# A change to a kernel

A Trainium2 kernel in raw Bass for eight cores. Each change is traced through the code before it is run; then its result is given, and at the end why.

## The inputs

From the reference program:

~~~python
kernel_name = 'mk_adj_resnorm_d2_adj_256_128d64'
~~~

The reference program's inputs, by name, type and shape, before any split over the cores:

~~~text
x: float32 [8, 2048, 256]
adj: int32 [2048, 2048]
L0_gnn_Wq: float32 [256, 256]
L0_gnn_bq: float32 [256]
L0_gnn_Wk: float32 [256, 256]
L0_gnn_bk: float32 [256]
L0_gnn_Wv: float32 [256, 256]
L0_gnn_bv: float32 [256]
L0_gnn_Wo: float32 [256, 256]
L0_gnn_bo: float32 [256]
L0_gnn_gamma: float32 [256]
L0_gnn_beta: float32 [256]
L1_gnn_W: float32 [256, 256]
L1_gnn_a: float32 [4, 128]
~~~

## The kernel

This version passes the check below. Parts that the changes do not touch are left out, as marked.

~~~python
from contextlib import ExitStack
import concourse.bass as bass
from concourse import mybir
ALU = mybir.AluOpType
ACT = mybir.ActivationFunctionType
AX = mybir.AxisListType
F32 = mybir.dt.float32
F16 = mybir.dt.float16
BF16 = mybir.dt.bfloat16
I32 = mybir.dt.int32
CORES = 8
P = 128
N, F = 2048, 256
H, D = 4, 64
CHUNK = 256
NC = N // CHUNK
NT = N // P
GROUP = 512
NG = N // GROUP
GT = GROUP // P
FT = F // P
DV = D + 1
DX = 2 * DV
HALF = N // 2
HT = HALF // P
CLIP = 80.0
EPS = 1e-5
SHIFT0 = 5.84
SHIFT1 = 8.3177661667
STEP = float(2 ** 30)
UNITS = NG * NC * H
PER_G = NC * H
STEPS = NG * NC
CTX_LAG, DEN_LAG, ADD_LAG = 4, 4, 5
PROBS, LOWS = 5, 4
LOW_EVERY = 8
SLOTS = 3
PIECES = 2 * H
PT = NT // 2
DMA = 16
def unit(k):
    return k // PER_G, k % PER_G // H, k % H
def adds_until(k):
    g, c, h = unit(k)
    return g * (PER_G - H) + ((c - 1) * H + h + 1 if c else 0)
def low_by_vector(k):
    return k % LOW_EVERY == LOW_EVERY - 1 or k == UNITS - 1
def lows(k):
    by_vector = sum(low_by_vector(i) for i in range(k + 1))
    return by_vector, k + 1 - by_vector
def piece(p, jt):
    if p < EARLY and jt < PT:
        return p
    h = PASSES[p][0]
    return W_PIECES.index((h, jt // PT, h))
def wide(p, jt):
    if p < H:
        return jt % 2 == 0 or p < EARLY and jt < PT
    return p >= LAST - 1 or jt % 2 == 0 or jt in (5, 11)
def narrow_before(m):
    return sum(not wide(p, jt) for p, jt in SEQ[:m])
def side_jobs():
    jobs = [(("V", 0, 0), 0, 1), (("V", 0, 1), 1, 1)]
# ... lines 64 to 67 left out
    for g in range(1, NG):
# ... lines 69 to 79 left out
        jobs += [(job, PER_G * g + u, n) for job, u, n in sorted(at, key=lambda a: a[1])]
    return jobs
FIRST_JOBS = [("Q", 0, 0), ("K", 0, 0), ("Q", 0, 1), ("K", 0, 1)]
SIDE_JOBS = side_jobs()
DRAIN_JOBS = [("T2", NG - 2, 0), ("T2", NG - 2, 1)]
NORM_JOBS = [("T1", NG - 1, 0), ("T1", NG - 1, 1), ("Wo", NG - 1, 0), ("Wo", NG - 1, 1)]
FILL_JOBS = [("AB", NG - 2, 0), ("Wh", NG - 2, 0), ("Wh", NG - 2, 1), ("AT", NG - 2, 0)]
LAST_JOBS = [("T2", NG - 1, 0), ("T2", NG - 1, 1), ("AB", NG - 1, 0), ("max", 0, 0), ("max", 1, 0),
             ("Wh", NG - 1, 0), ("Wh", NG - 1, 1), ("AT", NG - 1, 0)]
ORDER = FIRST_JOBS + [job for job, _, _ in SIDE_JOBS] + DRAIN_JOBS + NORM_JOBS + FILL_JOBS + LAST_JOBS
JOB = {job: i for i, job in enumerate(ORDER)}
PIECE_AT = {u + i: (job, i, n) for job, u, n in SIDE_JOBS for i in range(n)}
ENDED_AT = {u + n - 1: job for job, u, n in SIDE_JOBS}
SIDE = 6
PASSES = ([(0, 0, HT), (1, 0, HT), (0, HT, HT), (1, HT, HT), (2, 0, HT), (3, 0, HT), (2, HT, HT)] +
          [(H - 1, t, GT) for t in range(HT, NT, GT)])
LAST = len(PASSES) - 1
LOADS = LAST
EARLY = 2
SEQ = ([(p, jt) for p in range(EARLY) for jt in range(PT)] + [(p, jt) for p in range(EARLY) for jt in range(PT, NT)] +
       [(p, jt) for p in range(EARLY, len(PASSES)) for jt in range(NT)])
M_AT = {tile: m for m, tile in enumerate(SEQ)}
SCALE_AT = {M_AT[p, NT - 1] + 4: p for p in range(LAST)}
W_PIECES = [(0, 0, 2), (1, 0, 3), (0, 1, 0), (1, 1, 1), (0, 0, 0), (1, 0, 1), (2, 0, 2), (2, 1, 2), (3, 0, 3), (3, 1, 3)]
BY_VECTOR = (2, 3)
W_HIGH_AT = {19 + 8 * i: 4 + i for i in range(len(W_PIECES) - 4)}
ELU_AT = {(4, 5): 0, (4, 9): 1, (4, 13): 2, (5, 6): 3, (5, 12): 4, (6, 6): 5, (7, 9): 6, (8, 9): 7}
PROJECTED = ("Q", "K", "V")
PROJECTIONS = [job for job in ORDER if job[0] in PROJECTED]
QK = [job for job in PROJECTIONS if job[0] != "V"]
TURNS = [job for job in ORDER if job[0] in ("T1", "T2")]
def build(nc, xT, x, adjT, WqT, WkT, WvT, WoT, bq, bk, bv, bo, gamma, beta, W1, a1, out):
    with ExitStack() as ctx:
        def sb(name, shape, dt):
            return ctx.enter_context(nc.sbuf_tensor(name, shape, dt))
        def sem(name):
            return ctx.enter_context(nc.semaphore(name))
        edge = sb("edge", [P, NT, N], BF16)
        clip_hi = sb("clip_hi", [P, 2, 2, GROUP], BF16)
        adj_in = sb("adj_in", [P, 2, 2, GROUP], I32)
        xt_wh = sb("xt_wh", [P, NT * H * DV], F32)
        xk = sb("xk", [P, 2, GT, F], F32)
        w_t = sb("w_t", [P, 4, FT, F], F32)
# ... lines 123 to 158 left out
        gat_rden = sb("gat_rden", [P, HT], F32)
        sizes = {"q16": 4096, "k16": 4096, "v_hi": NC * H * DV, "v_lo": NC * H * D, "probs": PROBS * 1024, "low": LOWS * 512,
                 "parts": 1024, "ctx": 2048}
        sizes1 = {"w_hi": H * NT * DX // 2, "w_lo": H * NT * DX // 2, "steps": 2 * HALF, "g": 2 * HALF, "n": 2 * HALF,
                  "ctx1": NT * F, "prod_b": PT * DX}
        room = sb("room", [P, max(sum(sizes.values()), sum(sizes1.values()))], F32)
        place = {}
        for layer in (sizes, sizes1):
            at = 0
            for name, size in layer.items():
                place[name] = room[:, at:at + size]
                at += size
        q16 = place["q16"].bitcast(F16).rearrange("p (s k h n) -> p s k h n", s=2, k=2, h=H)
        k16 = place["k16"].bitcast(F16).rearrange("p (c h n) -> p c h n", c=NC, h=H)
        v_hi = place["v_hi"].bitcast(BF16).rearrange("p (c h t d) -> p c h t d", c=NC, h=H, t=2)
        v_lo = place["v_lo"].bitcast(F16).rearrange("p (c h t d) -> p c h t d", c=NC, h=H, t=2)
        probs = place["probs"].rearrange("p (u j n) -> p u j n", u=PROBS, j=2)
        probs_hi = place["probs"].bitcast(BF16).rearrange("p (u j n w) -> p u j n w", u=PROBS, j=2, w=2)[:, :, :, :, 1]
        probs_lo = place["low"].bitcast(F16).rearrange("p (u j n) -> p u j n", u=LOWS, j=2)
        parts = place["parts"].bitcast(F16).rearrange("p (s k n) -> p s k n", s=2, k=2)
        ctx0 = place["ctx"].rearrange("p (s t f) -> p s t f", s=2, t=GT)
        a_all = ctx0[:, 1, 0:2, :].rearrange("p t f -> p (t f)").rearrange("p (h s d) -> p h s d", h=H, s=2)
        wa_prod = ctx0[:, 1, 2:4, :].rearrange("p t (h d) -> p t h d", h=H)
        bv_all = ctx0[:, 1, 0, :].rearrange("p (f n) -> p f n", f=FT)
        x_t = xt_wh[:, 0:NG * FT * GROUP].rearrange("p (g f n) -> p g f n", g=NG, f=FT)
        turned = w_t[:, 1:3, :, :].rearrange("p w t f -> p (w t f)").rearrange("p (f n) -> p f n", f=FT)
        wh = xt_wh[:, :].rearrange("p (t h d) -> p t h d", t=NT, h=H)
        x1_all = xt_wh[:, 0:NT * F].rearrange("p (t f) -> p t f", f=F)
        w_hi = place["w_hi"].bitcast(BF16).rearrange("p (h t d) -> p h t d", h=H, t=NT)
        w_lo = place["w_lo"].bitcast(F16).rearrange("p (h t d) -> p h t d", h=H, t=NT)
        step_bufs = place["steps"].bitcast(BF16).rearrange("p (u n) -> p u n", u=4)
        g_bufs = place["g"].bitcast(BF16).rearrange("p (u n) -> p u n", u=4)
        n_bufs = place["n"].bitcast(BF16).rearrange("p (u n) -> p u n", u=4)
        ctx1 = place["ctx1"].rearrange("p (t f) -> p t f", f=F)
        prod_b = place["prod_b"]
        prod_a = xk[:, :, :, :].rearrange("p s t f -> p (s t f)")[:, 0:PT * DX]
        prod_0 = xt_wh[:, GT * (NG - 2) * H * DV:GT * (NG - 1) * H * DV].rearrange("p (t d) -> p t d", d=DX)
        prods = [b.rearrange("p (t d) -> p t d", d=DX) for b in (prod_a, prod_b)]
        elu_e = w_t[:, :, :, :].rearrange("p w t f -> p (w t f)").rearrange("p (u t d) -> p u t d", u=4, t=HT)
        gat_s = clip_hi[:, :, :, :].rearrange("p s j n -> p (s j n)").bitcast(F32)[:, 0:HT * DV].rearrange(
            "p (t d) -> p t d", d=DV)
        a_bc = adj_in[:, :, :, :].bitcast(F32).rearrange("p s j n -> p s (j n)")
        ps = ctx.enter_context(nc.psum_tensor("ps", [P, 8, 512], F32))
        a_dram = nc.dram_tensor("a_scratch", (NG, H, GROUP), F32, kind="Internal").ap()
        x1_dram = nc.dram_tensor("x1_scratch", (N, F), F32, kind="Internal").ap()
        s_wq = sem("wq_loaded")
        s_wk = sem("wk_loaded")
        s_b = sem("qkv_biases_loaded")
        s_wv = sem("wv_loaded")
        s_wl = sem("other_weights_loaded")
        s_xt = [sem(f"xt_loaded{g}") for g in range(NG)]
        s_xk = [sem(f"x_loaded{i}") for i in range(2)]
        s_adj = [sem(f"adj_loaded{i}") for i in range(2)]
        s_setup = sem("pool_setup")
        s_const = sem("consts_set")
        s_edge = sem("edge_made")
        s_ch = sem("clip_hi_made")
        s_s0 = sem("scores_filled")
        s_cl = sem("scores_clipped")
        s_e0 = sem("probs_made")
        s_lo_v = sem("probs_low_by_vector")
        s_lo_p = sem("probs_low_by_pool")
        s_o0 = sem("ctx_filled")
        s_rd = sem("rden_made")
        s_sc = sem("ctx_scaled")
        s_add = sem("ctx_added")
        s_fill = sem("side_filled")
        s_rs = sem("resid_made")
        s_hi = sem("projection_high_made")
        s_qkl = sem("qk_low_made")
        s_vl = sem("v_low_made")
        s_kst = [sem(f"k_stacked{p}") for p in range(FT)]
        s_qst = [sem(f"q_stacked{p}") for p in range(FT)]
        s_bv = sem("bv_on_all_columns")
        s_bias = sem("biases_made")
        s_wa = sem("wa_made")
        s_tt = sem("turned_copied")
        s_beta = sem("beta_added")
        s_mv = sem("means_and_variances")
        s_nst = sem("norm_factor_steps")
        s_lnf = sem("first_norm_factors")
        s_ln1 = sem("first_norm_applied")
        s_gam = sem("gamma_applied")
        s_z = sem("residual_added")
        s_ln2 = sem("second_norm_factors")
        s_x1 = sem("x1_made")
        s_x1s = sem("x1_stored")
        s_ab = sem("ab_copied")
        s_ar = sem("a_rows_made")
        s_as = sem("a_rows_stored")
        s_whc = sem("wh_copied")
        s_wh1 = sem("wh_ones_set")
        s_gv = sem("gat_vector")
        s_xy = sem("gat_exps")
        s_ge = sem("early_gat_vector")
# ... lines 254 to 275 left out
        def bank_of(job):
            return SIDE + JOB[job] % 2
        def copies_until(kind, g):
            return TURNS.index((kind, g, 1)) + 1
        def x1_t(g):
            if g == NG - 1:
                return turned
            return xt_wh[:, (2048, 3072, 3120)[g]:][:, 0:FT * GROUP].rearrange("p (f n) -> p f n", f=FT)
        def used(job):
            kind, g, i = job
            if kind in ("Q", "K"):
                return s_qkl, QK.index(job) + 1
            return {"V": (s_vl, 2 * g + i + 1), "bias": (s_bias, 1),
                    "T1": (s_tt, TURNS.index(job) + 1 if job in TURNS else 0),
                    "T2": (s_tt, TURNS.index(job) + 1 if job in TURNS else 0),
                    "Wo": (s_rs, 2 * g + i + 1), "Wh": (s_whc, 2 * g + i + 1),
                    "AB": (s_ab, g + 1), "AT": (s_ar, g + 1), "max": (s_gv, 2 * g + 2),
                    "early max": (s_ge, 2 * g + 2)}[kind]
        def prod(r):
            return prod_0 if r < EARLY else prods[r % 2]
        def piece_tiles(r):
            h, kh, place_h = W_PIECES[r]
            return slice(PT * kh, PT * kh + PT), h, place_h
        block = ctx.enter_context(nc.Block())
        @block.sync
        def _(sp):
            def load_adj(s):
                g, c = divmod(s, NC)
                if s >= 2:
                    sp.wait_ge(s_edge, s - 1)
                src = adjT[c * CHUNK:(c + 1) * CHUNK, g * GROUP:(g + 1) * GROUP].rearrange("(j p) n -> p j n", p=P)
                sp.dma_start(adj_in[:, s % 2, :, :], src).then_inc(s_adj[s % 2], DMA)
            def load_xt(g):
                src = xT[:, g * GROUP:(g + 1) * GROUP].rearrange("(f p) n -> p f n", p=P)
                sp.dma_start(x_t[:, g, :, :], src).then_inc(s_xt[g], DMA)
            def load_x(g):
                if g >= 2:
                    sp.wait_ge(s_x1s, DMA * (g - 1))
                    sp.wait_ge(s_fill, JOB["T2", g - 2, 1] + 1)
                src = x[g * GROUP:(g + 1) * GROUP, :].rearrange("(t p) f -> p t f", p=P)
                sp.dma_start(xk[:, g % 2, :, :], src).then_inc(s_xk[g % 2], DMA)
            def stack_k(tg, p):
                sp.wait_ge(s_qkl, QK.index(("K", tg, p)) + 1)
                for e in range(2):
                    for k in range(2):
                        sp.dma_start(k16[D * k:D * k + D, 2 * tg:2 * tg + 2, 2 * p + e, :],
                                     parts[D * e:D * e + D, 1, k, :].rearrange("p (c n) -> p c n", c=2)
                                     ).then_inc(s_kst[p], DMA)
            def stack_q(g, p):
                sp.wait_ge(s_qkl, QK.index(("Q", g, p)) + 1)
                if g >= 2:
                    sp.wait_ge(s_s0, PER_G * (g - 1))
                for e in range(2):
                    for k in range(2):
                        sp.dma_start(q16[D * k:D * k + D, g % 2, :, 2 * p + e, :],
                                     parts[D * e:D * e + D, 0, :, :]).then_inc(s_qst[p], DMA)
            def store_a(g):
                sp.wait_ge(s_ar, g + 1)
                sp.dma_start(a_dram[g].rearrange("h (t n) -> (h t) n", t=GT), a_rows[:, :]).then_inc(s_as, DMA)
            def store_x1(g):
                sp.wait_ge(s_x1, g + 1)
                dst = x1_dram[g * GROUP:(g + 1) * GROUP, :].rearrange("(t p) f -> p t f", p=P)
                sp.dma_start(dst, xk[:, g % 2, :, :]).then_inc(s_x1s, DMA)
            sp.dma_start(w_t[:, 0, :, :], WqT.rearrange("(t p) f -> p t f", p=P)).then_inc(s_wq, DMA)
# ... lines 340 to 346 left out
            def load_later(s):
                if s in (0, 1):
                    load_xt(2 + s)
                if s == 2:
                    sp.dma_start(w_t[:, 3, :, :], WoT.rearrange("(t p) f -> p t f", p=P)).then_inc(s_wl, DMA)
                    sp.dma_start(w1[:, :, :], W1.rearrange("(t p) f -> p t f", p=P)).then_inc(s_wl, DMA)
                    sp.dma_start(a_all, a1.rearrange("h (s d) -> h s d", s=2).partition_broadcast(P)).then_inc(s_wl, DMA)
                if s == 3:
                    for t, v in ((gamma_all, gamma), (beta_all, beta), (bias_all, bo)):
                        sp.dma_start(t[:, :], v.partition_broadcast(P)).then_inc(s_wl, DMA)
                if s in (4, 6):
                    load_x(s // 2 - 2)
# ... lines 359 to 376 left out
            def load_a(i):
                h, t0, _ = PASSES[i]
                half = t0 // HT
                if i >= 2:
                    sp.wait_ge(s_st, M_AT[i - 2, NT - 1] + 1)
                src = a_dram[2 * half:2 * half + 2, h, :].partition_broadcast(P)
                sp.dma_start(a_bc[:, i % 2, :].rearrange("p (g n) -> p g n", g=2), src).then_inc(s_abc[i % 2], DMA)
            store_x1(NG - 2)
            sp.wait_ge(s_edge, STEPS)
            sp.wait_ge(s_as, DMA * 2)
            for i in range(EARLY):
# ... lines 388 to 408 left out
        def _(pool):
            nc.gpsimd.memset(consts[:, 0:1], SHIFT0).then_inc(s_setup, 1)
            nc.gpsimd.memset(consts[:, 1:2], SHIFT1).then_inc(s_setup, 1)
            nc.gpsimd.memset(consts[:, 2:3], -CLIP).then_inc(s_setup, 1)
            nc.gpsimd.memset(v_hi[:, :, :, :, D:DV].rearrange("p c h t d -> p (c h t) d"), 1.0).then_inc(s_setup, 1)
            nc.gpsimd.memset(ident[:, :], 0.0).then_inc(s_setup, 1)
            nc.gpsimd.memset(ones[:, :], 1.0).then_inc(s_setup, 1)
# ... lines 416 to 419 left out
            def low0(k):
                pool.wait_ge(s_e0, k + 1)
                if k >= LOWS:
                    pool.wait_ge(s_o0, k - LOWS + 1)
                nc.gpsimd.tensor_tensor(probs_lo[:, k % LOWS, :, :], probs[:, k % PROBS, :, :], probs_hi[:, k % PROBS, :, :],
                                        ALU.subtract).then_inc(s_lo_p, 1)
            def add_to_x(g, row, i):
                two = slice(2 * i, 2 * i + 2)
                return nc.gpsimd.tensor_tensor(xk[:, g % 2, two, :], xk[:, g % 2, two, :],
                                               row[:, :].unsqueeze(1).to_broadcast([P, 2, F]), ALU.add)
            def add_beta(g, i):
                pool.wait_ge(s_rs, 2 * g + i + 1)
                add_to_x(g, beta_all, i).then_inc(s_beta, 1)
            def norm_out(g, part, i):
                z = ctx0[:, g % 2, 2 * i:2 * i + 2, :]
                if part == 0:
                    pool.wait_ge(s_ln1, 2 * g + i + 1)
                    nc.gpsimd.tensor_tensor(z, z, gamma_all[:, :].unsqueeze(1).to_broadcast([P, 2, F]),
                                            ALU.mult).then_inc(s_gam, 1)
                else:
                    pool.wait_ge(s_gam, 2 * g + i + 1)
                    pool.wait_ge(s_beta, 2 * g + i + 1)
                    nc.gpsimd.tensor_tensor(z, z, xk[:, g % 2, 2 * i:2 * i + 2, :], ALU.add).then_inc(s_z, 1)
            norms = 0
            def norm_factors(n, ready, at=0):
                nonlocal norms
                norms += 1
                of = slice(at, at + n)
                pool.wait_ge(s_mv, norms)
                nc.gpsimd.tensor_scalar(var[:, of], mv[:, of, 1], EPS, 1.0, ALU.add, ALU.mult).then_inc(s_nst, 1)
                nc.gpsimd.tensor_scalar(neg_mean[:, of], mv[:, of, 0], -1.0, 1.0, ALU.mult, ALU.mult).then_inc(s_nst, 1)
                pool.wait_ge(s_nst, 3 * norms)
                nc.gpsimd.tensor_tensor(rstd[:, of], var[:, of], neg_half[:, of], ALU.pow).then_inc(s_nst, 1)
                pool.wait_ge(s_nst, 3 * norms + 1)
                nc.gpsimd.tensor_tensor(shift[:, of], neg_mean[:, of], rstd[:, of], ALU.mult).then_inc(ready, 1)
            def ones_of_wh(g):
                pool.wait_ge(s_fill, JOB["Wh", g, 0] + 1)
                nc.gpsimd.memset(wh[:, GT * g:GT * g + GT, :, D:DV].rearrange("p t h d -> p (t h) d"),
                                 1.0).then_inc(s_wh1, 1)
# ... lines 459 to 488 left out
            def products_low(r):
                tiles, _, place_h = piece_tiles(r)
                pool.wait_ge(s_wh, r + 1)
                nc.gpsimd.tensor_tensor(w_lo[:, place_h, tiles, :], prod(r), w_hi[:, place_h, tiles, :],
                                        ALU.subtract).then_inc(s_wlo, 1)
            pool.wait_ge(s_xy0, 2)
            nc.gpsimd.tensor_scalar(gat_y0[:, :, :], gat_y0[:, :, :], -1.0, 0.0, ALU.mult, ALU.add).then_inc(s_y0, 1)
# ... lines 496 to 519 left out
            def fill(job):
                if JOB[job] >= 2:
                    pe.wait_ge(*used(ORDER[JOB[job] - 2]))
                return ps[:, bank_of(job), :]
# ... lines 524 to 539 left out
            def bias(job):
                o = fill(job)
                pe.wait_ge(s_wl, DMA * 6)
                pe.wait_ge(s_bv, 1)
                for f in range(FT):
                    last = nc.tensor.matmul(o[:, 0:F], bv_all[:, f, :], w_t[:, 3, f, :],
                                            start=(f == 0), stop=(f == FT - 1))
                last.then_inc(s_fill, 1)
            def turn(job):
                kind, g, f = job
                o = fill(job)
                if f == 0 and kind == "T1":
                    pe.wait_ge(s_const, 1)
                    pe.wait_ge(s_add, adds_until(PER_G * (g + 1) - 1))
                elif f == 0:
                    pe.wait_ge(s_x1, g + 1)
                src = (ctx0 if kind == "T1" else xk)[:, g % 2, :, :]
                for t in range(GT):
                    last = nc.tensor.transpose(o[:, t * P:t * P + P], src[:, t, f * P:f * P + P], ident[:, :])
                last.then_inc(s_fill, 1)
# ... lines 560 to 577 left out
            def node_scores(job, i, n):
                g = job[1]
                o = fill(job) if i == 0 else ps[:, bank_of(job), :]
                pe.wait_ge(s_tt, copies_until("T2", g))
                pe.wait_ge(s_wa, 1)
                for t in range(GT * i // n, GT * (i + 1) // n):
                    for f in range(FT):
                        last = nc.tensor.matmul(o[:, t * 2 * H:(t + 1) * 2 * H], x1_t(g)[:, f, t * P:t * P + P],
                                                wa[:, f, :, :], start=(f == 0), stop=(f == FT - 1))
                if i == n - 1:
                    last.then_inc(s_fill, 1)
            def rows_of_a(job):
                o = fill(job)
                pe.wait_ge(s_ab, job[1] + 1)
                nc.tensor.transpose(o[0:H * GT, 0:P], a_group[:, :], ident[:, :]).then_inc(s_fill, 1)
            def maximum(job):
                o = fill(job)
                ready = s_gv if job[0] == "max" else s_ge
                if job[1] == 0:
                    pe.wait_ge(ready, 1)
                    nc.tensor.transpose(o[0:H, 0:P], gat_max[:, :], ident[:, :]).then_inc(s_fill, 1)
                else:
                    pe.wait_ge(ready, 3)
                    nc.tensor.matmul(o[:, 0:H], ones[0:H, :], gat_diag[:, :], start=True,
                                     stop=True).then_inc(s_fill, 1)
            def side(job, i=0, n=1):
                kind = job[0]
                if kind in ("Wo", "Wh"):
                    by_tokens(job, i, n)
                elif kind in PROJECTED:
                    project(job, i, n)
                elif kind == "AB":
                    node_scores(job, i, n)
                else:
                    {"bias": bias, "T1": turn, "T2": turn, "AT": rows_of_a,
                     "max": maximum, "early max": maximum}[kind](job)
# ... lines 614 to 718 left out
        def _(act):
            def filled(job):
                act.wait_ge(s_fill, JOB[job] + 1)
                return ps[:, bank_of(job), :]
            def high(job):
                kind, g, i = job
# ... lines 725 to 735 left out
            def copy_turned(job):
                o = filled(job)
                dst = turned if job[0] == "T1" else x1_t(job[1])
                nc.scalar.activation(dst[:, job[2], :], o, ACT.Copy).then_inc(s_tt, 1)
            def copy_wh(job):
                kind, g, i = job
                o = filled(job)
                nc.scalar.activation(wh[:, GT * g + 2 * i:GT * g + 2 * i + 2, :, 0:D],
                                     o.rearrange("p (t h d) -> p t h d", t=2, h=H), ACT.Copy).then_inc(s_whc, 1)
            def copy_a(job):
                o = filled(job)
                if job[1] >= 1:
                    act.wait_ge(s_as, DMA * job[1])
                nc.scalar.activation(a_rows[:, :], o[0:H * GT, 0:P], ACT.Copy).then_inc(s_ar, 1)
            def side(job):
                use = {"Q": high, "K": high, "V": high, "T1": copy_turned, "T2": copy_turned, "Wh": copy_wh,
                       "AT": copy_a}.get(job[0])
                if use:
                    use(job)
            def exp0(k):
                act.wait_ge(s_cl, k + 1)
                nc.scalar.activation(probs[:, k % PROBS, :, :], probs[:, k % PROBS, :, :], ACT.Exp, scale=0.125,
                                     bias=consts[:, 0:1]).then_inc(s_e0, 1)
            def apply_norm(g, second, t):
                act.wait_ge(s_ln2 if second else s_lnf, g + 1)
                z = ctx0[:, g % 2, t, :]
                return nc.scalar.activation(xk[:, g % 2, t, :] if second else z, z, ACT.Identity,
                                            scale=rstd[:, t:t + 1], bias=shift[:, t:t + 1])
            def post(g, u):
                if u in (19, 20):
                    i = u - 19
                    apply_norm(g, False, 2 * i)
                    apply_norm(g, False, 2 * i + 1).then_inc(s_ln1, 1)
                if u in (31, 32):
                    i = u - 31
                    apply_norm(g, True, 2 * i)
                    last = apply_norm(g, True, 2 * i + 1)
                    if i == 1:
                        last.then_inc(s_x1, 1)
            def scale0(k):
# ... lines 776 to 782 left out
                for t in range(GT):
                    o = ps[:, 4 + k % 2, t * DV:t * DV + D]
                    last = nc.scalar.activation(o if c else ctx0[:, g % 2, t, h * D:h * D + D], o, ACT.Copy,
                                                scale=rden[:, k % 4, t:t + 1])
                last.then_inc(s_sc, 1)
            act.dma_start(w_t[:, 1, :, :], WkT.rearrange("(t p) f -> p t f", p=P)).then_inc(s_wk, DMA)
            for k, v in enumerate((bq, bk, bv)):
                act.dma_start(b_qkv[:, k, :], v).then_inc(s_b, DMA)
            act.dma_start(x_t[:, 1, :, :], xT[:, GROUP:2 * GROUP].rearrange("(f p) n -> p f n", p=P)).then_inc(s_xt[1], DMA)
            act.wait_ge(s_setup, 6)
            act.wait_ge(s_b, 3 * DMA)
# ... lines 794 to 816 left out
            def w_high(r):
                tiles, _, place_h = piece_tiles(r)
                act.wait_ge(s_pr, 2 * r + 2)
                if r >= EARLY and place_h >= H - EARLY:
                    act.wait_ge(s_o1, EARLY * PT)
                nc.scalar.activation(w_hi[:, place_h, tiles, :], prod(r), ACT.Copy).then_inc(s_wh, 1)
            def step(m):
                p, jt = SEQ[m]
                h, t0, n = PASSES[p]
                i = min(p, LOADS - 1)
                if jt == 0:
                    act.wait_ge(s_abc[i % 2], DMA * (i // 2 + 1))
                if m >= 4:
                    act.wait_ge(s_g, m - 3)
                at = t0 % HT * P
                nc.scalar.activation(step_bufs[:, m % 4, 0:n * P], a_bc[:, i % 2, at:at + n * P], ACT.Relu, scale=STEP,
                                     bias=b_step[:, h, jt:jt + 1]).then_inc(s_st, 1)
            def elu_exp(p):
                h, t0, n = PASSES[p]
                act.wait_ge(s_c1, p + 1)
                if p >= 4:
                    act.wait_ge(s_elu, p - 3)
                nc.scalar.activation(elu_e[:, p % 4, 0:n, :], ctx1[:, t0:t0 + n, h * D:h * D + D],
                                     ACT.Exp).then_inc(s_ee, 1)
            def result(t):
                act.wait_ge(s_ln3, max(t // GT, 1))
                done = nc.scalar.activation(x1_all[:, t, :], ctx1[:, t, :], ACT.Identity,
                                            scale=rstd[:, t % HT:t % HT + 1], bias=shift[:, t % HT:t % HT + 1])
                if t % GT == GT - 1:
                    done.then_inc(s_res, 1)
            def fit(p):
                h = PASSES[p][0]
                act.wait_ge(s_o1, (p + 1) * PT)
                act.wait_ge(s_xy, 5)
                for k0, k1, ns in ((0, 2, SLOTS), (2, 3, HT - 2 * SLOTS)):
                    o = ps[:, 3 * p + k0:3 * p + k1, 0:ns * DX].rearrange("p k (s d) -> p k s d", d=DX)
                    for i in range(2):
                        part = o[:, :, :, i * DV:(i + 1) * DV]
                        last = nc.scalar.activation(part, part, ACT.Copy, scale=gat_fit[:, i, h:h + 1])
                last.then_inc(s_fit, 1)
# ... lines 857 to 879 left out
            side(("Wh", NG - 1, 0))
            side(("Wh", NG - 1, 1))
            act.wait_ge(s_bst, 2)
            step(13)
            step(14)
            w_high(2)
            fit(0)
            step(15)
            w_high(3)
            for m in range(16, len(SEQ)):
                p, jt = SEQ[m]
                step(m)
                if m == 21:
                    side(("AT", NG - 1, 0))
                if m == 18:
                    fit(1)
                if m in W_HIGH_AT:
                    w_high(W_HIGH_AT[m])
                if (p, jt - 1) in ELU_AT:
                    elu_exp(ELU_AT[p, jt - 1])
                if p == LAST - 1 and jt >= NT - GT:
                    result(jt - NT + GT)
            for t in range(GT, 3 * GT):
                result(t)
            elu_exp(LAST)
            for t in range(NT - 2, NT):
                result(t)
        @block.vector
        def _(dve):
            steps = 0
            def did(instruction):
                nonlocal steps
                steps += 1
                return instruction.then_inc(s_dve, 1)
            def settled(but=0):
                dve.wait_ge(s_dve, steps - but)
            def filled(job):
                dve.wait_ge(s_fill, JOB[job] + 1)
                return ps[:, bank_of(job), :]
            def in_turns(a):
                return a.rearrange("p j n -> p n j")
            def make_edge(s):
                g, c = divmod(s, NC)
                dve.wait_ge(s_adj[s % 2], DMA * (s // 2 + 1))
                nc.vector.tensor_scalar(in_turns(edge[:, 2 * c:2 * c + 2, g * GROUP:(g + 1) * GROUP]),
                                        in_turns(adj_in[:, s % 2, :, :]), 0.0, 1.0, ALU.is_equal, ALU.subtract).then_inc(s_edge, 1)
            def low(job):
                kind, g, i = job
                dve.wait_ge(s_hi, PROJECTIONS.index(job) + 1)
                o = ps[:, bank_of(job), :]
                if kind == "V":
                    nc.vector.tensor_tensor(v_lo[:, 2 * g + i, :, :, :], o.rearrange("p (t h d) -> p h t d", t=2, h=H),
                                            v_hi[:, 2 * g + i, :, :, 0:D], ALU.subtract).then_inc(s_vl, 1)
                else:
                    s = "QK".index(kind)
                    nc.vector.scalar_tensor_tensor(out=parts[:, s, 1, :], in0=o, scalar=b_qkv[:, s, i:i + 1],
                                                   in1=parts[:, s, 0, :], op0=ALU.add,
                                                   op1=ALU.subtract).then_inc(s_qkl, 1)
            def finish_bias(job):
                o = filled(job)
                nc.vector.scalar_tensor_tensor(out=bias_all[:, :], in0=o[:, 0:F], scalar=float(NC),
                                               in1=bias_all[:, :], op0=ALU.mult, op1=ALU.add).then_inc(s_bias, 1)
            def make_clip(s):
                g, c = divmod(s, NC)
                dve.wait_ge(s_edge, s + 1)
                nc.vector.tensor_scalar(clip_hi[:, s % 2, :, :], edge[:, 2 * c:2 * c + 2, g * GROUP:(g + 1) * GROUP],
                                        -2 * CLIP, -CLIP, ALU.mult, ALU.add).then_inc(s_ch, 1)
            def make_wa(part):
                s = part // 2
                if part == 0:
                    dve.wait_ge(s_wl, DMA * 6)
                settled()
                for f in range(FT):
                    if part % 2 == 0:
                        last = nc.vector.tensor_tensor(wa_prod[:, f, :, :],
                                                       w1[:, f, :].rearrange("p (h d) -> p h d", h=H),
                                                       a_all[:, :, s, :], ALU.mult)
                    else:
                        last = nc.vector.tensor_reduce(wa[:, f, s, :], wa_prod[:, f, :, :], AX.X, ALU.add)
                if part < 3:
                    did(last)
                else:
                    last.then_inc(s_wa, 1)
                    nc.vector.tensor_copy(bv_all, b_qkv[:, 2, :].unsqueeze(2).to_broadcast([P, FT, P])).then_inc(s_bv, 1)
            def resid(job):
                kind, g, i = job
                o = filled(job)
                dve.wait_ge(s_xk[g % 2], DMA * (g // 2 + 1))
                two = slice(2 * i, 2 * i + 2)
                nc.vector.tensor_tensor(ctx0[:, g % 2, two, :], o.rearrange("p (t f) -> p t f", t=2),
                                        xk[:, g % 2, two, :], ALU.add).then_inc(s_rs, 1)
            def statistics(src, tiles, at=0):
                for i, t in enumerate(tiles):
                    did(nc.vector.bn_stats(stats[:, at + i, :], src[:, t, :]))
            def spread(n, at=0):
                settled()
                for t in range(at, at + n):
                    last = nc.vector.bn_aggr(mv[:, t, :], stats[:, t, :])
                last.then_inc(s_mv, 1)
            def copy_ab(job):
                g = job[1]
                o = filled(job)
                if g >= 1:
                    dve.wait_ge(s_fill, JOB["AT", g - 1, 0] + 1)
                by_part = o[:, 0:GT * 2 * H].rearrange("p (t s h) -> p s h t", s=2, h=H)
                for s in range(2):
                    nc.vector.tensor_copy(ab[:, s, :, GT * g:GT * g + GT], by_part[:, s, :, :])
                nc.vector.tensor_copy(a_group[:, :].rearrange("p (h t) -> p h t", h=H),
                                      by_part[:, 0, :, :]).then_inc(s_ab, 1)
            def greatest(part, kind, ready, tiles):
                if part == 0:
                    dve.wait_ge(s_ab, tiles.stop // GT)
                    nc.vector.tensor_reduce(gat_max[:, :], ab[:, 1, :, tiles], AX.X, ALU.max).then_inc(ready, 1)
                else:
                    o = filled((kind, 0, 0))
                    nc.vector.tensor_reduce(gat_max4[:, :], o[0:H, 0:P], AX.X, ALU.max).then_inc(ready, 1)
                    dve.wait_ge(ready, 2)
                    nc.vector.tensor_scalar(gat_diag[:, :], ident[0:H, 0:H], gat_max4[:, 0:1], None,
                                            ALU.mult).then_inc(ready, 1)
# ... lines 999 to 1016 left out
            def post_last():
# ... lines 1018 to 1029 left out
                for t in range(GT):
                    did(nc.vector.scalar_tensor_tensor(out=z[:, t, :], in0=z[:, t, :], scalar=mv[:, t, 0:1],
                                                       in1=gamma_all[:, :], op0=ALU.subtract, op1=ALU.mult))
                copy_ab(("AB", NG - 2, 0))
                settled()
# ... lines 1035 to 1046 left out
                for t in range(GT):
                    last = nc.vector.tensor_scalar(xk[:, g % 2, t, :], z[:, t, :], mv[:, t, 0:1],
                                                   rstd[:, t:t + 1], ALU.subtract, ALU.mult)
                last.then_inc(s_x1, 1)
            def beside0(k, j):
                g, u = divmod(k, PER_G)
                if g >= 1:
                    post(g - 1, u, j)
                if g >= 2:
                    post(g - 2, PER_G + u, j)
            def clip0(k):
                g, c, h = unit(k)
                dve.wait_ge(s_s0, k + 1)
                if h == 0:
                    dve.wait_ge(s_ch, g * NC + c + 1)
                if k >= PROBS:
                    dve.wait_ge(s_o0, k - PROBS + 1)
                nc.vector.scalar_tensor_tensor(out=probs[:, k % PROBS, :, :], in0=ps[:, 2 * (k % 2):2 * (k % 2) + 2, :],
                                               scalar=-CLIP, in1=clip_hi[:, (g * NC + c) % 2, :, :],
                                               op0=ALU.max, op1=ALU.min).then_inc(s_cl, 1)
            def low0(k):
                dve.wait_ge(s_e0, k + 1)
                if k >= LOWS:
                    dve.wait_ge(s_o0, k - LOWS + 1)
                nc.vector.tensor_tensor(probs_lo[:, k % LOWS, :, :], probs[:, k % PROBS, :, :], probs_hi[:, k % PROBS, :, :],
                                        ALU.subtract).then_inc(s_lo_v, 1)
            def invert0(k):
                dve.wait_ge(s_o0, k + 1)
                if k >= 4:
                    dve.wait_ge(s_sc, k - 3)
                nc.vector.reciprocal(rden[:, k % 4, :], ps[:, 4 + k % 2, D:GT * DV:DV]).then_inc(s_rd, 1)
            def add0(k):
                g, c, h = unit(k)
                dve.wait_ge(s_sc, k + 1)
                if c >= 2:
                    dve.wait_ge(s_add, adds_until(k - H))
                acc = ctx0[:, g % 2, :, h * D:h * D + D]
                o = ps[:, 4 + k % 2, 0:GT * DV].rearrange("p (t d) -> p t d", d=DV)[:, :, 0:D]
                nc.vector.tensor_tensor(acc, o, acc, ALU.add).then_inc(s_add, 1)
            def products(r):
                tiles, h, _ = piece_tiles(r)
                dve.wait_ge(s_wlo, EARLY)
                dve.wait_ge(s_wh1, NG)
                dve.wait_ge(s_whc, 2 * NG)
                dve.wait_ge(s_x1s, DMA * NG)
                dve.wait_ge(s_fill, JOB["T2", NG - 1, 1] + 1)
                for i, f in enumerate((gat_x, gat_y)):
                    nc.vector.tensor_tensor(prod(r)[:, :, i * DV:(i + 1) * DV], wh[:, tiles, h, :],
                                            f[:, h, tiles].unsqueeze(2).to_broadcast([P, PT, DV]),
                                            ALU.mult).then_inc(s_pr, 1)
            def products_low(r):
                tiles, _, place_h = piece_tiles(r)
                dve.wait_ge(s_wh, r + 1)
                nc.vector.tensor_tensor(w_lo[:, place_h, tiles, :], prod(r), w_hi[:, place_h, tiles, :],
                                        ALU.subtract).then_inc(s_wlo, 1)
            def mask1(m):
                p, jt = SEQ[m]
                _, t0, n = PASSES[p]
                made = narrow_before(m)
                there = edge[:, jt, t0 * P:(t0 + n) * P]
                dve.wait_ge(s_st, m + 1)
                if m >= 4:
# ... lines 1109 to 1115 left out
            def scale1(p):
                h, first, n = PASSES[p]
                o = ps[:, 3 * (p % 2):3 * (p % 2) + 3, 0:SLOTS * DX].rearrange("p k (s d) -> p k s d", d=DX)
                full = n // SLOTS
                pieces = ((0, full, SLOTS), (full, full + 1, n - full * SLOTS))
                dve.wait_ge(s_o1, M_AT[p, NT - 1] + 1)
                settled()
                for k0, k1, ns in pieces:
# ... lines 1124 to 1126 left out
                    did(nc.vector.tensor_tensor(gat_s[:, t0:t1, :].rearrange("p (k s) d -> p k s d", s=ns),
                                                o[:, k0:k1, 0:ns, DV:DX],
                                                cb.unsqueeze(3).to_broadcast([P, k1 - k0, ns, DV]), ALU.mult))
                settled()
                for k0, k1, ns in pieces:
                    t0 = k0 * SLOTS
                    gs = gat_s[:, t0:t0 + (k1 - k0) * ns, :].rearrange("p (k s) d -> p k s d", s=ns)
                    did(nc.vector.tensor_tensor(gs, o[:, k0:k1, 0:ns, 0:DV], gs, ALU.add))
                settled()
                did(nc.vector.tensor_scalar(gat_den[:, 0:n], gat_s[:, 0:n, D], 1e-37, None, ALU.max))
                settled()
                did(nc.vector.reciprocal(gat_rden[:, 0:n], gat_den[:, 0:n]))
                settled()
                nc.vector.tensor_tensor(ctx1[:, first:first + n, h * D:h * D + D], gat_s[:, 0:n, 0:D],
                                        gat_rden[:, 0:n].unsqueeze(2).to_broadcast([P, n, D]),
                                        ALU.mult).then_inc(s_c1, 1)
            def elu(p):
                h, t0, n = PASSES[p]
                tiles, cols = slice(t0, t0 + n), slice(h * D, h * D + D)
                e, o = elu_e[:, p % 4, 0:n, :], ctx1[:, tiles, cols]
                if p == 0:
                    dve.wait_ge(s_x1m, 1)
                dve.wait_ge(s_ee, p + 1)
                did(nc.vector.scalar_tensor_tensor(out=e, in0=e, scalar=1.0, in1=x1_all[:, tiles, cols],
                                                   op0=ALU.min, op1=ALU.add))
                settled()
                nc.vector.scalar_tensor_tensor(out=o, in0=o, scalar=0.0, in1=e,
                                               op0=ALU.max, op1=ALU.add).then_inc(s_elu, 1)
            def beside1(m):
                p, jt = SEQ[m]
                if m in SCALE_AT:
                    scale1(SCALE_AT[m])
                if (p, jt) in ELU_AT:
                    elu(ELU_AT[p, jt])
                if (p, jt) in ((LAST - 2, 11), (LAST - 2, 13)):
                    i = jt // 2 - 5
                    dve.wait_ge(s_elu, 6)
                    statistics(ctx1, range(GT * i, GT * i + GT), GT * i)
                if (p, jt) == (LAST - 1, 0):
                    spread(HT)
                if (p, jt) == (LAST, 11):
                    dve.wait_ge(s_elu, LAST)
                    statistics(ctx1, range(2 * GT, 3 * GT))
                if (p, jt) == (LAST, 12):
                    dve.wait_ge(s_ln3, 1)
                    spread(GT)
            make_edge(0)
            make_clip(0)
            dve.wait_ge(s_b, 3 * DMA)
            for job in FIRST_JOBS:
                low(job)
            for k in range(UNITS):
                s = k // H + 1
                beside0(k, 0)
                clip0(k)
                beside0(k, 1)
                if k and low_by_vector(k - 1):
                    low0(k - 1)
                if k >= ADD_LAG and unit(k - ADD_LAG)[1]:
                    add0(k - ADD_LAG)
                if k >= DEN_LAG:
                    invert0(k - DEN_LAG)
                beside0(k, 2)
                if k % H == 1 and s < STEPS:
                    make_edge(s)
                if k % H == 2 and s < STEPS:
                    make_clip(s)
                if ENDED_AT.get(k - 1) in PROJECTIONS:
                    low(ENDED_AT[k - 1])
                if 19 <= k < 23:
                    make_wa(k - 19)
                if k == 27:
                    finish_bias(("bias", 0, 0))
            for k in range(UNITS, UNITS + ADD_LAG):
                add0(k - ADD_LAG)
                if k - DEN_LAG < UNITS:
                    invert0(k - DEN_LAG)
                if k == UNITS:
                    low0(UNITS - 1)
                if k == UNITS + 1:
                    o = filled(("early max", 1, 0))
                    nc.vector.tensor_copy(gat_b0[:, :], o[:, 0:H]).then_inc(s_ge, 1)
                    dve.wait_ge(s_ge, 4)
                    nc.vector.tensor_tensor(gat_nd0[:, :, :], gat_b0[:, :].unsqueeze(2).to_broadcast([P, H, PT]),
                                            ab[:, 1, :, 0:PT], ALU.subtract).then_inc(s_ge, 1)
            early = GT * (NG - 2)
            dve.wait_ge(s_ab, NG - 2)
# ... lines 1214 to 1231 left out
            dve.wait_ge(s_gv, 4)
            top = gat_b[:, :].unsqueeze(2).to_broadcast([P, H, NT])
            nc.vector.tensor_tensor(gat_nd[:, :, :], top, ab[:, 1, :, :], ALU.subtract).then_inc(s_gv, 1)
            nc.vector.tensor_tensor(gat_c[:, :, :], top, ab[:, 0, :, :], ALU.add).then_inc(s_gv, 1)
            nc.vector.tensor_tensor(gat_less[:, :], gat_b0[:, :], gat_b[:, :], ALU.subtract).then_inc(s_gv, 1)
            dve.wait_ge(s_xy, 3)
            did(nc.vector.tensor_scalar(gat_y[:, :, :], gat_y[:, :, :], -1.0, None, ALU.mult))
# ... lines 1239 to 1259 left out
def kernel(x, adj, L0_gnn_Wq, L0_gnn_bq, L0_gnn_Wk, L0_gnn_bk, L0_gnn_Wv, L0_gnn_bv, L0_gnn_Wo, L0_gnn_bo,
# ... lines 1261 to 1264 left out
    def by_partition(v):
        return _np.ascontiguousarray(_np.asarray(v).reshape(FT, P).T)
    def across(w):
        return _np.ascontiguousarray(_np.asarray(w).T)
    x = _np.asarray(x)
    shared = {"adjT": across(adj), "WqT": across(L0_gnn_Wq), "WkT": across(L0_gnn_Wk), "WvT": across(L0_gnn_Wv),
# ... lines 1271 to 1276 left out
    args = [nc.dram_tensor(n, maps[0][n].shape, mybir.dt.from_np(maps[0][n].dtype), kind="ExternalInput").ap()
            for n in names]
    args.append(nc.dram_tensor("out", (N, F), F32, kind="ExternalOutput").ap())
    build(nc, *args)
    r = _run(nc, maps, core_ids=list(range(CORES)))
    return _np.stack([r.results[i]["out"] for i in range(CORES)], axis=0)
~~~

## The check

Each version is built for the chip and then run in the instruction-level simulator with its race detector on. The run must end, and the outputs must be finite and agree with the reference within bounds. A version can fail by a data race, a semaphore race, a deadlock, NaN or inf, wrong values, a read of memory that it has not written, or a refusal by the build. The simulator fills memory that was never written with NaN and refuses most reads of bytes that still belong to an earlier tile.

## Change 1, to the kernel above

~~~diff
--- before.py
+++ after.py
@@ -199,6 +199,7 @@
             "p (t d) -> p t d", d=DV)
         a_bc = adj_in[:, :, :, :].bitcast(F32).rearrange("p s j n -> p s (j n)")
         ps = ctx.enter_context(nc.psum_tensor("ps", [P, 8, 512], F32))
+        one = ps[:, 4, GT * DV:GT * DV + 2]
         a_dram = nc.dram_tensor("a_scratch", (NG, H, GROUP), F32, kind="Internal").ap()
         x1_dram = nc.dram_tensor("x1_scratch", (N, F), F32, kind="Internal").ap()
         s_wq = sem("wq_loaded")
@@ -211,6 +212,7 @@
         s_adj = [sem(f"adj_loaded{i}") for i in range(2)]
         s_setup = sem("pool_setup")
         s_const = sem("consts_set")
+        s_one = sem("one_set")
         s_edge = sem("edge_made")
         s_ch = sem("clip_hi_made")
         s_s0 = sem("scores_filled")
@@ -916,13 +918,13 @@
             def filled(job):
                 dve.wait_ge(s_fill, JOB[job] + 1)
                 return ps[:, bank_of(job), :]
-            def in_turns(a):
-                return a.rearrange("p j n -> p n j")
             def make_edge(s):
                 g, c = divmod(s, NC)
                 dve.wait_ge(s_adj[s % 2], DMA * (s // 2 + 1))
-                nc.vector.tensor_scalar(in_turns(edge[:, 2 * c:2 * c + 2, g * GROUP:(g + 1) * GROUP]),
-                                        in_turns(adj_in[:, s % 2, :, :]), 0.0, 1.0, ALU.is_equal, ALU.subtract).then_inc(s_edge, 1)
+                nc.vector.scalar_tensor_tensor(out=edge[:, 2 * c:2 * c + 2, g * GROUP:(g + 1) * GROUP],
+                                               in0=adj_in[:, s % 2, :, :], scalar=0.0,
+                                               in1=one[:, :].unsqueeze(2).to_broadcast([P, 2, GROUP]),
+                                               op0=ALU.is_equal, op1=ALU.subtract).then_inc(s_edge, 1)
             def low(job):
                 kind, g, i = job
                 dve.wait_ge(s_hi, PROJECTIONS.index(job) + 1)
@@ -1170,6 +1172,8 @@
                 if (p, jt) == (LAST, 12):
                     dve.wait_ge(s_ln3, 1)
                     spread(GT)
+            nc.vector.memset(one, 1.0).then_inc(s_one, 1)
+            dve.wait_ge(s_one, 1)
             make_edge(0)
             make_clip(0)
             dve.wait_ge(s_b, 3 * DMA)
~~~

### Trace

1. The hunks, in order.
 - Hunk 1 names `one = ps[:, 4, GT * DV:GT * DV + 2]`, which is fp32 columns 260 and 261 of PSUM bank 4 on all 128 partitions.
 - Hunk 2 adds the semaphore `s_one`.
 - Hunk 3 drops `in_turns` and turns `make_edge` into a `scalar_tensor_tensor`. It reads `adj_in` and the broadcast `one`, and writes `edge` in (j, n) order.
 - Hunk 4 adds a Vector memset of `one` to 1.0 and a wait before `make_edge(0)`.

2. Arithmetic and shapes. `one` is [P, 2]; `unsqueeze(2)` and the broadcast give [P, 2, 512]. This matches `adj_in[:, s % 2, :, :]` and the slice of `edge`. The value is (adj == 0) - 1: adj 0 gives 0 and adj 1 gives -1, as in the old tensor_scalar. Element order changes on both sides together, so the values are equal.

3. Legality. in0 is int32 in SBUF, in1 is fp32 in PSUM and the output is bf16 in SBUF. Only one tensor input is in PSUM, which the Vector engine permits. The memset writes a 4-byte dtype into PSUM.

4. First read of `one`. The memset increments `s_one` to 1, and `dve.wait_ge(s_one, 1)` stands before `make_edge(0)`. Nobody else increments `s_one`, so read-after-write is ordered here.

5. Does anything overwrite columns 260 and 261 while `make_edge` still needs them? The layer-0 drain accesses shown use columns 0 to 259: `t * DV:t * DV + D`, `D:GT * DV:DV` and `0:GT * DV`. A context matmul with start clears written bits over the bank but leaves data alone. Layer 1 uses `0:SLOTS * DX` = 390 columns of banks 3 to 5 for odd passes, which does cover 260. The last `make_edge(31)` is at k = 121, and masks come after k = 127 on the in-order Vector queue. The sums consume those masks, so the bytes survive by layout and by that dependency (the body of sums1 is left out).

6. Bytes aside, who else uses bank 4? Even units k use `ps[:, 4 + k % 2, ...]`: PE fills it (context0, left out), Vector inverts, ACT scales and Vector adds. The Trainium skill's PSUM page says that two engines on one bank and quadrant at once collide even at disjoint columns, reads against reads included. So each `make_edge` must be ordered against PE and ACT in bank 4.

7. Trip k = 1: `make_edge(1)`. Unit 0's context trails the scores by `CTX_LAG` = 4, and no earlier context used its bank. Scores of unit 4 reuse banks 0 and 1, while clips only for units 0 and 1 have been issued. Whether context 0 follows them is in left-out lines; this trip is not decisive.

8. Trip k = 5. Before it, k = 4 ran `invert0(0)`, raising `s_rd` to 1, which frees ACT to run `scale0(0)`: it reads bank 4 with `o = ps[:, 4 + k % 2, ...]`. At k = 5 Vector does `clip0(5)`, skips `add0(0)` because unit 0 has c = 0, does `invert0(1)` without a wait on `s_sc` since k < 4, and then `make_edge(2)` reads bank 4 for 1024 elements. No printed Vector wait before it covers `s_sc` >= 1. ACT's read of bank 4 and this read are unordered.

9. Middle trip k = 9. `add0(4)` waits `s_sc` >= 5, so the scaling of unit 4 is finished before `make_edge(3)`. ACT is therefore closed here. PE is not: `add0(4)` hands bank 4 to unit 6, whose clip was issued at trip 6, and scores of unit 10 need only clip 8, already issued. The latest wait of Vector on PE's context is `s_o0` >= 6 in `invert0(5)`, covering units 0 to 5. Context 6 writes bank 4 and signals `s_o0` = 7, which Vector awaits only at k = 10. So PE writes bank 4 while `make_edge(3)` reads it. Could PE wait on `s_edge` 4? Clips carry that dependency only for later units, so it does not hold unit 6.

10. Last trip k = 121: `add0(116)` frees bank 4, `invert0(117)` gives `s_o0` >= 118, and `make_edge(31)` runs beside context 118. The same opening recurs in each step with k % 4 == 1 from k = 9 to k = 121.

11. Deadlock: the removed code carried no wait, and the added wait follows its own memset on the same queue. `s_edge` counts stay at 32. Nothing stalls.

12. Weighing: values, operands and semaphores hold. The fault is the shared bank: `make_edge` reads bank 4 against ACT's scaling from k = 5 and against PE's context writes from k = 9, with no wait between. The bytes are disjoint, so only a bank-level check reports it. The forecast is a PSUM bank conflict.

Verdict before the run: it fails with a data race (chance of passing: 24 in 100).

### Result

The version failed with a data race.

~~~text
PsumBankConflict: PSUM bank conflict (core 0): DVE READ(ps) and the earlier PE WRITE(ps) both use PSUM bank 4, partitions 0-31, and nothing orders them: the earlier instruction is PE instruction #137 and engine DVE is only synchronized with PE instructions through #120.
Prior Instruction I-966 :  PE Matmult out=[dt.float32@ps_set+2178:[[4096, 128], [1, 65]]] in=[dt.bfloat16@room_set+16644:[[45120, 128], [1, 65]], dt.float16@room_set+37184:[[45120, 128], [1, 128]]] start_tensor_calc=False stop_tensor_calc=False tile_size=(128, 128) tile_position=(0, 0) 
Current Instruction I-12114 : DVE TensorScalarPtr wait:S[adj_loaded0]>=32 out=[dt.bfloat16@edge_set+8192:[[32768, 128], [2048, 2], [1, 512]]] in=[dt.int32@adj_in_set:[[2048, 128], [1, 1024]], 0, dt.float32@ps_set+2308:[[4096, 128], [1, 2], [0, 512]]] op0=AluOpType.is_equal reverse0=False op1=AluOpType.subtract reverse1=False apply_transpose=False is_tensor_scalar_addr=False is_scalar_tensor_tensor=True is_tensor_tensor_scan=False negate_second_output=False  update:S[edge_made]++1
~~~

## Trying a fix

Steps 6 and 9 found this fault, though PE strikes earlier: `adj_loaded0` >= 32 is `make_edge(2)`, k = 5. PE #137 writes 2178, unit 2's context in bank 4; `one` sits at 2308; Vector has seen only #120. All eight banks serve other work, so `one` needs SBUF.

~~~diff
--- before.py
+++ after.py
@@ -200,5 +200,5 @@
         a_bc = adj_in[:, :, :, :].bitcast(F32).rearrange("p s j n -> p s (j n)")
         ps = ctx.enter_context(nc.psum_tensor("ps", [P, 8, 512], F32))
-        one = ps[:, 4, GT * DV:GT * DV + 2]
+        one = sb("one", [P, 2], F32)
         a_dram = nc.dram_tensor("a_scratch", (NG, H, GROUP), F32, kind="Internal").ap()
         x1_dram = nc.dram_tensor("x1_scratch", (N, F), F32, kind="Internal").ap()
@@ -1173,5 +1173,5 @@
                     dve.wait_ge(s_ln3, 1)
                     spread(GT)
-            nc.vector.memset(one, 1.0).then_inc(s_one, 1)
+            nc.vector.memset(one[:, :], 1.0).then_inc(s_one, 1)
             dve.wait_ge(s_one, 1)
             make_edge(0)
~~~

`make_edge` no longer touches PSUM, so neither PE's context writes nor ACT's scaling can meet it in bank 4. The memset, `s_one`, the broadcast, the (j, n) order and the values stay. Only Vector touches the new tile. The main risk is space: eight more bytes per partition, beside allocations partly left out, with about 201 KB in the large printed tiles. Two SBUF inputs both start at partition 0, so no quadrant hazard arises. Chance of passing: 90 in 100.

The patched version passed the check.

The run confirms that with `one` in SBUF the conflict is gone and the tile fits; it was not run on a chip. The patch cures the fault: `make_edge` keeps the change's form, order and constant, and gives up the PSUM operand, so both tensor inputs are now in SBUF. "`one` needs SBUF" is too strong: waits ordering PE and ACT in bank 4 around each `make_edge` would also do.

## Why change 1 failed

The deciding rule stands in the message and in the Trainium skill's PSUM page: accesses by two engines to one bank and quadrant must be ordered, whatever the addresses. The original `make_edge` had no PSUM operand, so it needed no such order. By that page a chip raises `PSUM_COLLISION` when the accesses overlap, and the read can return wrong data, which would then reach `edge` (not run).

The trace in hindsight. The forecast was right. Steps 6 and 9 decided it: disjoint columns do not separate engines in one bank, and Vector has not awaited PE's newest context. Step 12 is false where it says "against PE's context writes from k = 9": the reported pair is already at k = 5, the context of unit 2 against `make_edge(2)`, with `s_o0` awaited only to 2. Step 8 examined that same trip but set only ACT's scaling of unit 0 against the read; that pair is likely also unordered, but it rests on the left-out part of `scale0` and the message does not name it. The PE waits in steps 7, 9 and 10 rest on left-out lines.

To carry over. When a change gives an instruction an operand in a PSUM bank, even in unused columns, check every read and write of it against all other engines' accesses to that bank and quadrant, starting from the first trip on which another engine uses the bank.
